# A change to a kernel

A Trainium2 kernel in Tile. Each change is traced through the code before it is run; then its result is given, and at the end why.

## The inputs

The reference program's inputs, by name, type and shape:

~~~text
x: float32 [8, 64, 64, 256]
L0_conv_w_qkv: float32 [256, 512]
L0_conv_b_qkv: float32 [512]
L0_conv_dw_kernel: float32 [3, 3, 256, 1]
L0_conv_dw_bias: float32 [256]
L0_conv_w_out: float32 [256, 256]
L0_conv_b_out: float32 [256]
L1_conv_wf: float32 [256, 32]
L1_conv_bf: float32 [32]
L1_conv_uf: float32 [1, 32]
L1_conv_wg: float32 [256, 32]
L1_conv_bg: float32 [32]
L1_conv_ug: float32 [1, 32]
L1_conv_wh: float32 [256, 32]
L1_conv_bh: float32 [32]
L1_conv_uh: float32 [1, 32]
L1_conv_wv: float32 [32, 256]
L1_conv_bv: float32 [256]
L1_conv_uv: float32 [1, 256]
L1_conv_gamma: float32 [1]
~~~

## The kernel

This version passes the check below. Parts that the changes do not touch are left out, as marked.

~~~python
from collections import defaultdict, deque
from contextlib import ExitStack
from functools import cache, partial
from types import SimpleNamespace
import concourse.bass as bass
import concourse.tile as tile
from concourse import mybir
from concourse._compat import with_exitstack
from concourse.masks import make_identity
F32 = mybir.dt.float32
I32 = mybir.dt.int32
AF = mybir.ActivationFunctionType
ALU = mybir.AluOpType
AX = mybir.AxisListType
P = 128
C = 256
H = W = 64
N = H * W
TB = 512
NB = N // TB
D = 32
NQ = P // D
L2_EPS = 1e-12
SUM_MAX, SUM_MIN = 1e20, 1e-20
def quad(r):
    return slice(r * D, (r + 1) * D)
HALVES = 2
QH = 5
AHEAD = 32
HV = (3, 6)
SCORES, VALUES, PROD, TURN, DRAIN = 0.96, 0.88, 0.86, 0.65, 0.11
EXP, EVICT, COPY, VIEW = 1.8, 0.62, 0.52, 0.42
ADD, NORM, SWISH, TAP, CONTEXT = 2.36, 2.5, 1.15, 0.77, 1.85
PE_LAG, LAG = 0.28, 0.1
SHUFFLE, LOAD, HALO = 8.0, 4.5, 2.6
class Task:
    def __init__(self, pieces, due=0, needs=(), after=(), ready=0, bank=False):
        self.pieces, self.due, self.ready = deque(pieces), due, ready
        self.needs, self.after, self.bank = list(needs), list(after), bank
        self.done, self.end, self.first = False, 0.0, None
    def begin(self):
        return max((n.end for n in self.needs), default=0.0)
    def work(self, engine):
        return sum(d for _, chain in self.pieces for e, d in chain if e == engine)
class Flow:
    def __init__(self):
        self.t = 0
        self.clock = dict(pe=0.0, act=0.0, dve=0.0)
        self.lanes = dict(pe=[], turn=[], act=[], dve=[], sp=[])
        self.open = None
        self.held = None
        self.exp_end = 0.0
    def add(self, lane, *args, **kw):
        task = Task(*args, **kw)
        task.lane = lane
        self.lanes[lane].append(task)
        return task
    def run(self, task):
        fn, chain = task.pieces.popleft()
        fn()
        now = task.begin()
        if task.lane == "sp":
            now = max(now, self.clock["pe"])
        for engine, took in chain:
            if engine in self.clock:
                now = max(now, self.clock[engine])
                self.clock[engine] = now + took
            now += took + (PE_LAG if engine == "pe" else LAG)
        task.end = now
        if task.bank:
            self.open = task if task.pieces else None
        if not task.pieces:
            task.done = True
            self.lanes[task.lane].remove(task)
    def require(self, *tasks):
        for task in tasks:
            while not task.done:
                self.require(*task.needs, *task.after)
                self.run(task)
    def waiting(self, lane):
        return [
            k
            for k in self.lanes[lane]
            if self.t >= k.ready
            and all(n.done for n in k.needs)
            and all(n.done for n in k.after)
            and (not k.bank or self.open in (None, k))
        ]
    def fill_pe(self, late):
        limit = self.exp_end + LAG - DRAIN
        begun = self.clock["pe"]
        while True:
            now = self.clock["pe"]
            tasks = [k for k in self.waiting("pe") if k.begin() <= now + 0.1]
            if not tasks:
                return
            if now == begun:
                total, rate = 0.0, 0.0
                soon = [k for k in self.lanes["pe"] + self.lanes["turn"] if k.due < self.t + AHEAD]
                for k in sorted(soon, key=lambda k: k.due):
                    total += k.work("pe")
                    rate = max(rate, total / max(1, k.due - self.t))
                goal = max(limit, begun + rate)
            for k in sorted(tasks, key=lambda k: (k is not self.open, k.due)):
                chain = dict(k.pieces[0][1])
                if k.due > self.t and "act" in chain:
                    evicted = max(self.clock["act"], now + chain["pe"] + PE_LAG) + chain["act"]
                    if evicted > late:
                        continue
                if now + chain["pe"] / 2 > goal and k.due > self.t:
                    continue
                self.run(k)
                break
            else:
                return
    def fill_act(self, late):
        while True:
            now = self.clock["act"]
            tasks = [
                k for k in self.waiting("act")
                if k.due <= self.t or max(now, k.begin()) + k.pieces[0][1][0][1] <= late
            ]
            if not tasks:
                return
            self.run(min(tasks, key=lambda k: k.due))
    def fill_dve(self):
        until = self.clock["pe"]
        while self.clock["dve"] < until:
            now = self.clock["dve"]
            tasks = self.waiting("dve")
            ready = [k for k in tasks if k.begin() <= now + 0.05]
            if ready:
                self.run(min(ready, key=lambda k: k.due))
                continue
            soon = min(tasks, key=lambda k: k.begin(), default=None)
            if soon is None or soon.begin() >= until:
                return
            self.run(soon)
    def step(self, scores, values):
        c = self.clock
        if scores:
            scores()
            c["pe"] = max(c["pe"] + DRAIN, self.exp_end + LAG) + SCORES
            c["act"] = max(c["act"], c["pe"] + PE_LAG) + EXP
            before, self.exp_end = self.exp_end, c["act"]
        else:
            before = self.exp_end
            c["pe"] = self.exp_end = max(c.values()) + 3.0
        for task in sorted(self.waiting("turn"), key=lambda k: k.due):
            if task.begin() <= c["pe"] + 0.1:
                self.run(task)
        if self.held:
            self.held()
            c["pe"] = max(c["pe"] + DRAIN, before + LAG) + VALUES
        self.held = values
        late = self.exp_end + LAG + DRAIN + SCORES + PE_LAG
        self.fill_act(late - 0.7)
        self.fill_pe(late)
        self.fill_act(late)
        self.fill_dve()
        for task in self.waiting("sp"):
            if task.due <= self.t:
                self.run(task)
        self.t += 1
    def drain(self):
        while any(self.lanes.values()) or self.held:
            self.step(None, None)
def part_of(n, terms):
    w = TB // HALVES
    return n % terms, slice(n // terms * w, (n // terms + 1) * w)
def product(nc, out, lhsT, rhs, start=True, stop=True):
    for r in range(lhsT.shape[1] // D):
        nc.tensor.matmul(out[quad(r), :], lhsT=lhsT[:, quad(r)], rhs=rhs, start=start, stop=stop)
@with_exitstack
def tile_attention_blocks(
    ctx: ExitStack,
    tc: tile.TileContext,
    xT: bass.AP,
    w_qkv: bass.AP,
    b_qkv: bass.AP,
    dw: bass.AP,
    dw_bias: bass.AP,
    w_out: bass.AP,
# ... lines 184 to 192 left out
):
    nc = tc.nc
    B = xT.shape[0]
    PSUM = bass.MemoryType.PSUM
    const = ctx.enter_context(tc.tile_pool(name="const", bufs=1))
    ps_mm = ctx.enter_context(tc.tile_pool(name="ps_mm", bufs=2, space=PSUM))
    def mm_tile(name):
        return ps_mm.tile([P, TB], F32, tag="mm", name=name)
    ident = const.tile([P, P], F32, name="ident")
    make_identity(nc, ident)
    ones = const.tile([P, P], F32, name="ones")
    nc.gpsimd.memset(ones, 1.0)
    wqkv_sb = const.tile([P, 2, 2 * C], F32, name="wqkv_sb")
    nc.sync.dma_start(out=wqkv_sb, in_=w_qkv.rearrange("(k p) m -> p k m", p=P))
    bqkv_sb = const.tile([P, 4], F32, name="bqkv_sb")
    nc.sync.dma_start(out=bqkv_sb, in_=b_qkv)
    dw_sb = const.tile([P, 2, 9], F32, name="dw_sb")
    nc.scalar.dma_start(out=dw_sb, in_=dw)
    nc.vector.tensor_scalar_mul(dw_sb, dw_sb, 1.0 / 6.0)
    dwb_sb = const.tile([P, 2], F32, name="dwb_sb")
    nc.scalar.dma_start(out=dwb_sb, in_=dw_bias)
    wout_sb = const.tile([P, 2, C], F32, name="wout_sb")
    nc.scalar.dma_start(out=wout_sb, in_=w_out.rearrange("(k p) m -> p k m", p=P))
    nc.vector.tensor_scalar_mul(wout_sb, wout_sb, 1.0 / 6.0)
    wcomb = const.tile([P, 2, 3 * D], F32, name="wcomb")
    bcomb = const.tile([P, 2], F32, name="bcomb")
    wv_sb = const.tile([P, NQ, C], F32, name="wv_sb")
    nc.gpsimd.memset(wv_sb, 0.0)
    bias_o = const.tile([P, 2], F32, name="bias_o")
    def second_layer_weights():
        prep_ctx = ExitStack()
        prep = prep_ctx.enter_context(tc.tile_pool(name="prep", bufs=2))
        def rows(ap, n, name):
            t = prep.tile([P, n], F32, name=name, bufs=1)
            nc.scalar.dma_start(out=t, in_=ap.to_broadcast([P, n]))
            return t
# ... lines 229 to 231 left out
        raw = prep.tile([P, 2, 3, D], F32, name="raw", bufs=1)
# ... lines 233 to 236 left out
        bout_c = prep.tile([P, 2], F32, name="bout_c", bufs=1)
        nc.scalar.dma_start(out=bout_c, in_=b_out)
        bv_c = prep.tile([P, 2], F32, name="bv_c", bufs=1)
        nc.scalar.dma_start(out=bv_c, in_=bv)
        b_raw = prep.tile([P, 2], F32, name="b_raw", bufs=1)
        nc.scalar.dma_start(out=b_raw, in_=bfgh)
        wv_raw = prep.tile([P, C], F32, name="wv_raw", bufs=1)
        for r in range(NQ):
            nc.scalar.dma_start(out=wv_raw[quad(r), :], in_=wv)
        def rsqrt_of(total, name):
            t = prep.tile([P, 1], F32, tag="sn_t", name=f"{name}_t")
            nc.vector.tensor_scalar_max(t, total, L2_EPS)
            nc.scalar.activation(t, t, AF.Sqrt)
            r = prep.tile([P, 1], F32, tag="sn_r", name=f"{name}_r")
            nc.vector.reciprocal(r, t)
            return r
        def inv_sigma(name, w3, u_r, kp):
            kc, n = len(w3), w3[0].shape[1]
            prod = prep.tile([P, C], F32, tag="sn_p", name=f"{name}_p")
# ... lines 256 to 258 left out
            a = prep.tile([P, 2], F32, tag="sn_a", name=f"{name}_a")
            nc.vector.tensor_reduce(a[:kp, :kc], pv, AX.X, ALU.add)
            a2 = prep.tile([P, 2], F32, tag="sn_a2", name=f"{name}_a2")
# ... lines 262 to 266 left out
            ss = prep.tile([P, 1], F32, tag="sn_s", name=f"{name}_s")
            nc.vector.tensor_reduce(ss, pa[:, :kc], AX.X, ALU.add)
            ra = rsqrt_of(ss, f"{name}_a")
            va = prep.tile([P, 2], F32, tag="sn_v", name=f"{name}_v")
            nc.vector.tensor_scalar_mul(va[:kp, :kc], a[:kp, :kc], ra[:kp])
            vb = prep.tile([P, 2, P], F32, tag="sn_vb", name=f"{name}_vb")
# ... lines 273 to 279 left out
            bs = prep.tile([P, C], F32, tag="sn_b", name=f"{name}_b")
# ... lines 281 to 286 left out
            sg = prep.tile([P, 1], F32, tag="sn_g", name=f"{name}_g")
            nc.vector.tensor_reduce(sg, prod[:, :n], AX.X, ALU.add)
            inv = prep.tile([P, 1], F32, tag="sn_i", name=f"{name}_i")
# ... lines 290 to 295 left out
        woutT = prep.tile([P, 2, C], F32, name="woutT", bufs=1)
# ... lines 297 to 315 left out
        for z, names in enumerate(((0, 1, 0, 1), (2, 2, 2, 2))):
            for r, name in enumerate(names):
                for k in range(2):
                    nc.tensor.matmul(
                        pb[quad(r), z : z + 1],
                        lhsT=fgh[:, k, quad(name)],
                        rhs=bout_c[:, k : k + 1],
                        start=(k == 0),
# ... lines 324 to 327 left out
        for r in range(NQ):
            nc.vector.tensor_scalar(
                wv_sb[quad(r), r, :], wv_raw[quad(r), :], inv[quad(r)], gam[quad(r)],
                ALU.mult, ALU.mult,
            )
# ... lines 333 to 335 left out
    seen = [const.tile([P, 2 * NB + 2, TB // D], F32, name=f"seen{i}") for i in range(2)]
    for t in seen:
        nc.gpsimd.memset(t, 1.0)
    def attention(images, load_x, out_rows, exact):
        pools = ExitStack()
        sfx = "e" if exact else ""
        out_bufs = 1 if exact else 2
        state = pools.enter_context(tc.tile_pool(name=f"state{sfx}", bufs=1))
        xpool = pools.enter_context(tc.tile_pool(name=f"xpool{sfx}", bufs=2))
        work = pools.enter_context(tc.tile_pool(name=f"work{sfx}", bufs=2))
        dram = pools.enter_context(
            tc.tile_pool(name=f"dram{sfx}", bufs=2, space=bass.MemoryType.DRAM)
        )
        ptp = pools.enter_context(tc.tile_pool(name=f"ptp{sfx}", bufs=3))
        ps_sc = pools.enter_context(tc.tile_pool(name=f"ps_sc{sfx}", bufs=1, space=PSUM))
        ps_av = pools.enter_context(tc.tile_pool(name=f"ps_av{sfx}", bufs=1, space=PSUM))
        qv = state.tile([P, NB, TB], F32, name="qv")
        kv = state.tile([P, NB, TB], F32, name="kv")
        act = [state.tile([P, 2, TB], F32, name=f"act{i}") for i in range(NB)]
        f4 = state.tile([P, N], F32, name="f4")
        gq = state.tile([P, 2, TB], F32, name="gq")
        h_sb = state.tile([P, N // P, D], F32, name="h_sb")
        all_scores = ps_sc.tile([P, NQ, TB], F32, name="s_all")
        def sc_tile(name):
            return all_scores
        def weights_of(sc, name, scale):
            pt = ptp.tile([P, NQ, TB], F32, tag="pt", name=name)
            nc.scalar.activation(pt, sc, AF.Exp, scale=scale)
            return pt
        def reciprocals(pz, rt, name):
            zt = work.tile([P, TB], F32, tag="zt", name=f"zt_{name}", bufs=1)
            nc.vector.transpose(zt, pz)
            z = zt.rearrange("p (b j) -> p b j", j=D)[:, :, 0]
            nc.vector.reciprocal(rt, z)
            rr = work.tile([P, TB], F32, tag="rr", name=f"rr_{name}", bufs=1)
            nc.vector.transpose(
                rr.rearrange("p (b j) -> p b j", j=D),
                rt.unsqueeze(2).to_broadcast([P, TB // D, D]),
            )
            return rr
        def negated_rows(negm, name):
            pm = mm_tile(f"pm_{name}")
            for r in range(NQ):
                for c in range(4):
                    nc.tensor.matmul(
                        pm[r * D : r * D + 1, c * P : (c + 1) * P],
                        lhsT=negm[:, c, r : r + 1],
                        rhs=ident,
                        start=True,
                        stop=True,
                    )
            nm = work.tile([P, TB], F32, tag="nm", name=f"nm_{name}", bufs=1)
            for r in range(NQ):
                row = slice(r * D, r * D + 1)
                nc.vector.tensor_copy(nm[row, :], pm[row, :])
            return nm
        def image(b):
            hv, qh, kh, kn, xt, vs, part = {}, {}, {}, {}, {}, {}, {}
            @cache
            def recs():
                return work.tile(
                    [P, 2 * NB + 2, TB // D], F32, tag="recs", name=f"recs_{b}", bufs=out_bufs
                )
            def note():
                for t, op in zip(seen, (ALU.max, ALU.min)):
                    nc.vector.tensor_tensor(t, t, recs(), op)
            def load(i):
                xt[i] = xpool.tile([P, 2, TB], F32, tag="x", name=f"x_{b}_{i}")
                nc.sync.dma_start(out=xt[i], in_=load_x(b, i))
            def project(i, m, n):
# ... lines 406 to 413 left out
                if n < 2 * HALVES - 1:
                    return
                bias = bqkv_sb[:, m : m + 1]
                if m == 0:
                    qh[i] = work.tile([P, TB], F32, tag="qh", name=f"qh_{b}_{i}", bufs=QH)
# ... lines 419 to 431 left out
                elif m == 2:
                    kh[i] = work.tile([P, TB], F32, tag="kh", name=f"kh_{b}_{i}", bufs=QH)
                    nc.scalar.activation(kh[i], pq, AF.Identity, bias=bias)
                else:
                    kn[i] = work.tile([P, TB], F32, tag="kn", name=f"kn_{b}_{i}", bufs=1)
# ... lines 437 to 443 left out
            def swish(i, half):
                k = (kn if half else kh)[i]
                t = work.tile([P, TB], F32, tag="relu", name=f"kt_{b}_{i}_{half}")
                nc.vector.tensor_scalar(t, k, 3.0, -3.0, ALU.min, ALU.max)
                v = state.tile(
# ... lines 449 to 463 left out
                if i:
                    before = hv[i - 1, half]
                    nc.gpsimd.tensor_copy(before[:, 9, 1 : W + 1], v[:, 1, 1 : W + 1])
                    nc.gpsimd.tensor_copy(v[:, 0, 1 : W + 1], before[:, 8, 1 : W + 1])
            def conv(i, half, taps):
                o = act[i][:, half, :].rearrange("p (r w) -> p r w", w=W)
                for tap in taps:
                    src = hv[i, half][:, tap // 3 : tap // 3 + 8, tap % 3 : tap % 3 + W]
                    wt = dw_sb[:, half, tap : tap + 1]
                    if tap == 0:
                        nc.scalar.activation(
                            o, src, AF.Identity, bias=dwb_sb[:, half : half + 1], scale=wt
                        )
                    else:
                        nc.vector.scalar_tensor_tensor(o, src, wt, o, ALU.mult, ALU.add)
            def sources(kind, i):
                return (qv[:, i, :], kv[:, i, :]) if kind else (qh[i], kh[i])
            def values(kind, i):
                k = sources(kind, i)[1]
                pt = mm_tile(f"pv_{b}_{kind}_{i}")
                for c in range(4):
                    cols = slice(c * P, (c + 1) * P)
                    product(nc, pt[:, cols], k[:, cols], ident)
                vs[kind, i] = work.tile([P, 4, P], F32, tag="vs", name=f"vs_{b}_{kind}_{i}")
                nc.scalar.copy(vs[kind, i], pt.rearrange("p (c d) -> p c d", c=4))
            def window_unit(kind, i):
                nm = f"{b}_{'hv'[kind]}{i}"
                u = {}
                def maxima():
                    q, k = sources(kind, i)
                    negm = work.tile([P, 4, NQ], F32, tag="negm", name=f"negm_{nm}")
                    for c in range(4):
                        sc = sc_tile(f"sm_{nm}_{c}")
                        for r in range(NQ):
                            nc.tensor.matmul(
                                sc[:, r, :], lhsT=q[quad(r), c * P : (c + 1) * P],
                                rhs=k[quad(r), :], start=True, stop=True,
                            )
                        nc.vector.tensor_reduce(negm[:, c, :], sc, AX.X, ALU.max, negate=True)
                    u["nm"] = negated_rows(negm, nm)
                def scores(c):
                    q, k = sources(kind, i)
                    if exact and c == 0:
                        maxima()
                    sc = sc_tile(f"s_{nm}_{c}")
                    for r in range(NQ):
                        nc.tensor.matmul(
                            sc[:, r, :], lhsT=k[quad(r), c * P : (c + 1) * P],
                            rhs=q[quad(r), :], start=True, stop=not exact,
                        )
                        if exact:
                            row = slice(r * D, r * D + 1)
                            nc.tensor.matmul(
                                sc[:, r, :], lhsT=ones[row, :], rhs=u["nm"][row, :],
                                start=False, stop=True,
                            )
                    u[c] = weights_of(sc, f"p_{nm}_{c}", D**-0.5)
                def weighted(c):
                    if c == 0:
                        u["num"] = ps_av.tile([P, TB], F32, tag="num", name=f"num_{nm}")
                    for r in range(NQ):
                        nc.tensor.matmul(
                            u["num"][quad(r), :], lhsT=vs[kind, i][:, c, quad(r)],
                            rhs=u[c][:, r, :], start=(c == 0), stop=(c == 3),
                        )
                def add():
                    u["acc"] = work.tile([P, NQ, TB], F32, tag="acc", name=f"acc_{nm}", bufs=1)
                    nc.vector.tensor_add(u["acc"], u.pop(0), u.pop(1))
                def sums(z):
                    if z == "acc":
                        u["sum"] = ps_av.tile([P, TB], F32, tag="sum", name=f"sum_{nm}")
                    pt = u.pop(z)
                    for r in range(NQ):
                        nc.tensor.matmul(
                            u["sum"][quad(r), :], lhsT=ones[:, :D], rhs=pt[:, r, :],
                            start=(z == "acc"), stop=(z == 3),
                        )
                def release():
                    u["num_sb"] = work.tile(
                        [P, TB], F32, tag="nums" if kind else "ctxh", name=f"nums_{nm}"
                    )
                    nc.scalar.copy(u["num_sb"], u["num"])
                def norm():
# ... lines 547 to 550 left out
                    if kind:
                        u["ctx"] = work.tile([P, NQ, P], F32, tag="shuf", name=f"shuf_{nm}")
                        via = dram.tile([P, NQ, P], F32, tag="via", name=f"via_{nm}")
                        nc.sync.dma_start(out=via, in_=num.rearrange("p (j c) -> p j c", j=4))
                        for j in range(4):
                            nc.sync.dma_start(
                                out=u["ctx"][quad(j), :, :],
                                in_=via.rearrange("(r d) j c -> d j r c", d=D)[:, j],
                            )
                def context():
                    a = act[i][:, kind, :]
                    if kind:
                        av = a.rearrange("p (s h m) -> p h s m", s=8, h=4)
                        ctx = u["ctx"].rearrange("p h (s m) -> p h s m", s=8)
                    else:
                        av, ctx = a, u["ctx"]
                    nc.vector.tensor_tensor(av, ctx, av, ALU.add)
                    r = work.tile([P, TB], F32, tag="relu", name=f"ct_{nm}")
                    nc.vector.tensor_scalar(r, a, 3.0, 0.0, ALU.add, ALU.max)
                    nc.vector.scalar_tensor_tensor(a, r, 6.0, a, ALU.min, ALU.mult)
                return SimpleNamespace(
                    steps=4, scores=scores, weighted=weighted, add=add, sums=sums,
                    release=release, norm=norm, context=context,
                )
            def fgh_tile(name):
                return work.tile([P, TB], F32, tag="fgh", name=f"{name}_{b}")
            def project_fg(p, n):
# ... lines 578 to 592 left out
                for i in (2 * p, 2 * p + 1):
                    z = i % 2 * 2
                    for r in range(NQ):
                        nc.sync.dma_start(out=f4[quad(r), i * TB : (i + 1) * TB], in_=t[quad(z)])
                    nc.sync.dma_start(out=gq[quad(i % NQ), i // NQ, :], in_=t[quad(z + 1)])
            def project_h(z, n):
                if n == 0:
# ... lines 600 to 602 left out
                for r in range(NQ):
                    nc.tensor.matmul(
                        pf[quad(r), cols],
                        lhsT=wcomb[:, k, quad(2)],
                        rhs=act[z * NQ + r][:, k, cols],
                        start=(k == 0), stop=(k == 1),
                    )
# ... lines 610 to 612 left out
            def turn_h(z):
                ph = mm_tile(f"ph_{b}_{z}")
                for c in range(4):
                    cols = slice(c * P, (c + 1) * P)
                    nc.tensor.transpose(ph[:, cols], part["ht", z][:, cols], ident)
                nc.vector.tensor_copy(
                    h_sb[:, z * 16 : (z + 1) * 16, :].rearrange("p (r c) d -> p c r d", c=4),
                    ph.rearrange("p (c r d) -> p c r d", c=4, d=D),
                )
            def global_unit(z):
                nm = f"{b}_l{z}"
                u = {}
                def maxima():
                    m = work.tile([P, 4, NQ, NB], F32, tag="max", name=f"max_{nm}", bufs=1)
                    for c in range(4):
                        for i in range(NB):
                            sc = sc_tile(f"sm_{nm}_{c}_{i}")
                            for r in range(NQ):
                                nc.tensor.matmul(
                                    sc[:, r, :],
                                    lhsT=gq[quad(r), z, c * P : (c + 1) * P],
                                    rhs=f4[quad(r), i * TB : (i + 1) * TB],
                                    start=True, stop=True,
                                )
                            nc.vector.tensor_reduce(m[:, c, :, i], sc, AX.X, ALU.max)
                    negm = work.tile([P, 4, NQ], F32, tag="negm", name=f"negm_{nm}")
                    nc.vector.tensor_reduce(negm, m, AX.X, ALU.max, negate=True)
                    u["nm"] = negated_rows(negm, nm)
                def scores(c):
                    if exact and c == 0:
                        maxima()
                    sc = sc_tile(f"s_{nm}_{c}")
                    for r in range(NQ):
                        nc.tensor.matmul(
                            sc[:, r, :], lhsT=f4[quad(r), c * P : (c + 1) * P],
                            rhs=gq[quad(r), z, :], start=True, stop=not exact,
                        )
                        if exact:
                            row = slice(r * D, r * D + 1)
                            nc.tensor.matmul(
                                sc[:, r, :], lhsT=ones[row, :], rhs=u["nm"][row, :],
                                start=False, stop=True,
                            )
                    u[c] = weights_of(sc, f"p_{nm}_{c}", 1.0)
                def weighted(c):
                    if c == 0:
                        u["num"] = ps_av.tile([P, TB], F32, tag="num", name=f"num_{nm}")
                    for r in range(NQ):
                        nc.tensor.matmul(
                            u["num"][quad(r), :], lhsT=h_sb[:, c, :], rhs=u[c][:, r, :],
                            start=(c == 0), stop=(c == 4 * NB - 1),
                        )
                def add(c):
                    if c == 1:
                        u["acc"] = work.tile([P, NQ, TB], F32, tag="acc", name=f"acc_{nm}", bufs=1)
                        nc.vector.tensor_add(u["acc"], u.pop(0), u.pop(1))
                    else:
                        nc.vector.tensor_add(u["acc"], u["acc"], u.pop(c))
                def release():
                    u["num_sb"] = work.tile([P, TB], F32, tag="nums", name=f"nums_{nm}")
                    nc.scalar.copy(u["num_sb"], u["num"])
                def sums():
                    u["sum"] = ps_av.tile([P, TB], F32, tag="sum", name=f"sum_{nm}")
                    for r in range(NQ):
                        nc.tensor.matmul(
                            u["sum"][quad(r), :], lhsT=ones[:, :D], rhs=u["acc"][:, r, :],
                            start=True, stop=True,
                        )
                def norm():
                    rr = reciprocals(u["sum"], recs()[:, 2 * NB + z, :], nm)
                    nc.vector.tensor_mul(u["num_sb"], u["num_sb"], rr)
                    if z and not exact:
                        note()
                def result(r, m, n):
# ... lines 687 to 689 left out
                    po = part["o", j, m]
                    rows = slice(m * P, (m + 1) * P)
                    k, cols = part_of(n, 3)
                    product(
                        nc,
                        po[:, cols],
                        wv_sb[:, r, rows] if k == 2 else wout_sb[:, k, rows],
                        u["num_sb"][:, cols] if k == 2 else act[j][:, k, cols],
                        k == 0,
                        k == 2,
                    )
                    if n == 3 * HALVES - 1:
                        ot = work.tile([P, TB], F32, tag="ot", name=f"ot_{nm}_{r}_{m}", bufs=out_bufs)
                        nc.scalar.activation(ot, po, AF.Identity, bias=bias_o[:, m : m + 1])
                        nc.sync.dma_start(out=out_rows(b, m)[:, j * TB : (j + 1) * TB], in_=ot)
                return SimpleNamespace(
                    steps=4 * NB, scores=scores, weighted=weighted, add=add,
                    release=release, sums=sums, norm=norm, result=result,
                )
            return SimpleNamespace(
                load=load, project=project, swish=swish, conv=conv, values=values,
                project_fg=project_fg, project_h=project_h, turn_h=turn_h,
# ... lines 712 to 714 left out
        flow = Flow()
        ims = [image(b) for b in images]
        units, t = [], 0
        def place(u, kind):
            nonlocal t
            u.t, u.kind = t, kind
            units.append(u)
            t += u.steps
# ... lines 723 to 738 left out
        def in_turn(tag, task):
            task.after += last_users[tag][-1:]
        def weights_ready(t):
            task = Task([])
            task.done, task.step = True, t
            weights[t] = task
            return task
        weights = {}
        for u in units:
# ... lines 748 to 768 left out
            else:
                acc = flow.add(
                    "dve", [(u.add, [("dve", ADD)])], u.t + 2, w[:2], ready=u.t + 2
                )
                in_turn("acc", acc)
                sums = []
                for z, need, due in (("acc", acc, 4), (2, w[2], 5), (3, w[3], 6)):
                    sums.append(
                        flow.add(
                            "pe", [(partial(u.sums, z), [("pe", PROD)])], u.t + due,
                            [need], sums[-1:], ready=u.t + due - 1,
                        )
                    )
# ... lines 782 to 785 left out
                total = sums[2]
            u.released = flow.add("act", [(u.release, [("act", COPY)])], e, ready=e)
            shuffle = [("dma", SHUFFLE)] if u.kind == "v" else []
            u.normed = flow.add(
                "dve", [(u.norm, [("dve", NORM), *shuffle])], e + 2, [total, u.released], ready=e
            )
            last_users["sum"].append(u.normed)
        queues = defaultdict(list)
        def two_behind(tag, first, *last):
            queue = queues[tag]
            if len(queue) > 1:
                first.after += queue[-2]
            queue.append(last)
        loads = []
        def load(im, i, *tasks):
            task = flow.add("sp", [(partial(im.load, i), [("dma", LOAD)])], 0)
            if len(loads) > 1:
                task.after += loads[-2]
            loads.append(tasks)
            for k in tasks:
                k.needs.append(task)
        def product_pieces(f, n, *end):
            pieces = [(partial(f, k), [("pe", PROD / HALVES)]) for k in range(n * HALVES)]
            pieces[-1] = (pieces[-1][0], [("pe", PROD / HALVES), *end])
            return pieces
        for n, im in enumerate(ims):
            last = ims[n - 1] if n else None
            h, v, l = im.h, im.v, im.l
            near, far, sw, cv, pv = {}, {}, {}, {}, {}
            im.near, im.far = near, far
            for i in range(NB):
                u = h[i]
                after = [near[i - 1, 0], near[i - 1, 2]] if i else []
                after += [sw[i - QH, 0], pv[0, i - QH]] if i >= QH else []
                ready = max(0, (last.l[0].t if last else u.t) - 4)
                for m in (0, 2):
                    near[i, m] = flow.add(
                        "pe", product_pieces(partial(im.project, i, m), 2, ("act", EVICT)),
                        u.t - 1, [], after, ready, True,
                    )
                pv[0, i] = flow.add(
                    "pe", [(partial(im.values, 0, i), [("pe", PROD), ("act", COPY)])], u.t,
                    [near[i, 2]], [], max(0, u.t - 3), True,
                )
                for m in (1, 3):
                    after = [sw[i - 1, 1]] if m == 3 and i else []
                    ready, due = (last.l[0].t, last.l[0].t + 5 * i + 9 + 12 * (i >= HV[1])) if last else (0, u.t + 1)
                    end = (("act", 2 * (VIEW if m == 1 else EVICT)),)
                    far[i, m] = flow.add(
                        "pe", product_pieces(partial(im.project, i, m), 2, *end), due,
                        [], after, ready, True,
                    )
                for half in range(2):
                    due = u.t + 2 if not half else (last.l[0].t + 5 * i + 10 + 12 * (i >= HV[1])) if last else u.t + 6
                    sw[i, half] = flow.add(
                        "dve", [(partial(im.swish, i, half), [("dve", SWISH), ("dma", HALO)])],
                        due, [far[i, 3] if half else near[i, 2]],
                        [sw[k, half] for k in (i - 1,) if i]
                        + ([cv[i - HV[half], half]] if i >= HV[half] else []),
                    )
                    for k in [i - 1] * (i > 0) + [i] * (i == NB - 1):
                        due = (h[k].t if not half else v[k].t) + 8
                        tap = flow.add(
                            "act", [(partial(im.conv, k, half, (0,)), [("act", EVICT)])],
                            due - 5, [sw[k, half], sw[i, half]],
                            last.results[k] if last else [],
                        )
                        taps = [
                            (partial(im.conv, k, half, (q,)), [("dve", TAP)]) for q in range(1, 9)
                        ]
                        cv[k, half] = flow.add("dve", taps, due, [tap])
            for i in range(NB):
                pv[1, i] = flow.add(
                    "pe", [(partial(im.values, 1, i), [("pe", PROD), ("act", COPY)])], v[i].t,
                    [far[k, 3] for k in range(NB)], [], v[i].t - 3, True,
                )
            context = {}
            for kind, us in enumerate((h, v)):
                for i, u in enumerate(us):
                    context[kind, i] = flow.add(
                        "dve", [(u.context, [("dve", CONTEXT)])], u.t + (12 if kind else 10),
                        [cv[i, kind], u.normed],
# ... lines 868 to 870 left out
            for kind, k in (("f", 0), ("f", 1), ("h", 0), ("f", 2), ("f", 3), ("h", 1)):
# ... lines 872 to 880 left out
                else:
                    due = l[0].t + 16 * k - 1
                    ph[k] = flow.add(
                        "pe", product_pieces(partial(im.project_h, k), 2, ("act", EVICT)),
                        due, [context[z, i] for z in range(2) for i in range(4 * k, 4 * k + 4)],
                        after, 0, True,
                    )
                    order.append(ph[k])
                    turned[k] = flow.add(
                        "turn", [(partial(im.turn_h, k), [("pe", TURN), ("dve", TAP)])], due + 1, [ph[k]]
                    )
            for z, u in enumerate(l):
                for r in range(NQ):
                    im.results[z * NQ + r] = [
                        flow.add(
                            "pe", product_pieces(partial(u.result, r, m), 3, ("act", EVICT)),
                            u.t + u.steps + (12 + 4 * r if z else 6 + 6 * r) + 2 * m, [u.normed], [], 0, True,
                        )
                        for m in range(2)
# ... lines 900 to 908 left out
            for z, u in enumerate(l):
                u.values = []
                u.used = [k for r in range(NQ) for k in im.results[z * NQ + r]]
            if exact:
                l[0].ahead = {0: [*order, *turned.values()]}
        for k, u in enumerate(units):
# ... lines 915 to 918 left out
        for n, im in enumerate(ims):
            for i in range(QH if n else 0, NB):
                more = [] if n else [im.far[i, 1], im.far[i, 3]]
                load(im, i, im.near[i, 0], im.near[i, 2], *more)
            if n + 1 < len(ims):
                nxt = ims[n + 1]
                load(nxt, 0, nxt.near[0, 0], nxt.near[0, 2])
                for i in range(NB):
                    load(nxt, i, nxt.far[i, 1], nxt.far[i, 3])
                    if i < QH - 1:
                        load(nxt, i + 1, nxt.near[i + 1, 0], nxt.near[i + 1, 2])
        def unit_scores(u, c):
            if u.kind:
                flow.require(*u.ahead.get(c, ()), *readers.pop(u.t + c - 3, ()))
            u.scores(c)
            if u.kind:
                weights[u.t + c].end = max(
                    flow.clock["act"], max(flow.clock["pe"], flow.exp_end) + SCORES + PE_LAG
                ) + EXP + LAG
        def unit_values(u, c, last):
            if c == 0 and u.kind:
                flow.require(*u.values, *([last.released] if last and last.kind else []))
            u.weighted(c)
        with tc.manual_schedule():
            last = None
            for u in units:
                for c in range(u.steps):
                    flow.step(partial(unit_scores, u, c), partial(unit_values, u, c, last))
                last = u
            flow.drain()
        pools.close()
    xv = xT.rearrange("b (k p) n -> b p k n", p=P)
    ov = out.rearrange("(b m p) n -> b m p n", m=2, p=P)
    attention(
        range(B),
        lambda b, i: xv[b, :, :, i * TB : (i + 1) * TB],
        lambda b, m: ov[b, m],
        exact=False,
    )
    check = ctx.enter_context(tc.tile_pool(name="check", bufs=1))
    lim = check.tile([P, 2], F32, name="lim")
    nc.vector.tensor_reduce(lim[:, 0:1], seen[0], AX.XY, ALU.max)
    nc.vector.tensor_reduce(lim[:, 1:2], seen[1], AX.XY, ALU.min)
    nc.vector.tensor_single_scalar(lim[:, 0:1], lim[:, 0:1], SUM_MAX, ALU.is_le)
    nc.vector.tensor_single_scalar(lim[:, 1:2], lim[:, 1:2], SUM_MIN, ALU.is_ge)
    good = mm_tile("good")
    nc.tensor.matmul(good[0:1, 0:2], lhsT=ones[:, 0:1], rhs=lim, start=True, stop=True)
    total = check.tile([1, 1], F32, name="total")
    nc.vector.tensor_reduce(total, good[0:1, 0:2], AX.X, ALU.add)
    flag = check.tile([1, 1], I32, name="flag")
    nc.vector.tensor_copy(flag, total)
    fine = nc.values_load(flag[0:1, 0:1], min_val=0, max_val=2 * P)
    with tc.If(fine < 2 * P):
        with tc.For_i(0, B) as b:
            attention(
# ... lines 974 to 977 left out
                lambda b, m: out[bass.ds(b * C + m * P, P), :],
                exact=True,
            )
def kernel(**inputs):
# ... lines 982 to 985 left out
    B = a["x"].shape[0]
    def columns(v, n):
        return v.reshape(n, P).T
    laid = {
        "xT": a["x"].reshape(B, N, C).transpose(0, 2, 1),
# ... lines 991 to 1008 left out
    for name, v in laid.items():
        v = np.ascontiguousarray(v)
        arrays[f"in_{name}"] = v
        args.append(
            nc.dram_tensor(f"in_{name}", v.shape, mybir.dt.from_np(v.dtype), kind="ExternalInput").ap()
        )
    args.append(nc.dram_tensor("out_0", (B * C, N), F32, kind="ExternalOutput").ap())
# ... lines 1016 to 1021 left out
~~~

## The check

Each version is built for the chip and then run in the instruction-level simulator with its race detector on. The run must end, and the outputs must be finite and agree with the reference within bounds. A version can fail by a data race, a semaphore race, a deadlock, NaN or inf, wrong values, a read of memory that it has not written, or a refusal by the build. The simulator fills memory that was never written with NaN and refuses most reads of bytes that still belong to an earlier tile. Tile gives a tile its slot at its first write; tiles of one tag take their slots in the order in which the code first writes them, while other ready work may be reordered; a deadlock over slots is found when the kernel is built.

## Change 1, to the kernel above

~~~diff
--- before.py
+++ after.py
@@ -29,7 +29,7 @@
 AHEAD = 32
 HV = (3, 6)
 SCORES, VALUES, PROD, TURN, DRAIN = 0.96, 0.88, 0.86, 0.65, 0.11
-EXP, EVICT, COPY, VIEW = 1.8, 0.62, 0.52, 0.42
+EXP, EVICT, COPY, VIEW = 1.88, 0.62, 0.52, 0.42
 ADD, NORM, SWISH, TAP, CONTEXT = 2.36, 2.5, 1.15, 0.77, 1.85
 PE_LAG, LAG = 0.28, 0.1
 SHUFFLE, LOAD, HALO = 8.0, 4.5, 2.6
@@ -87,7 +87,7 @@
             and (not k.bank or self.open in (None, k))
         ]
     def fill_pe(self, late):
-        limit = self.exp_end + LAG - DRAIN
+        limit = self.exp_end + LAG - DRAIN - SCORES / 2
         begun = self.clock["pe"]
         while True:
             now = self.clock["pe"]
@@ -140,8 +140,8 @@
         c = self.clock
         if scores:
             scores()
-            c["pe"] = max(c["pe"] + DRAIN, self.exp_end + LAG) + SCORES
-            c["act"] = max(c["act"], c["pe"] + PE_LAG) + EXP
+            c["pe"] = max(c["pe"] + DRAIN, self.exp_end + LAG - SCORES / 2) + SCORES
+            c["act"] = max(c["act"], c["pe"] - SCORES / 2 + PE_LAG) + EXP
             before, self.exp_end = self.exp_end, c["act"]
         else:
             before = self.exp_end
@@ -153,7 +153,7 @@
             self.held()
             c["pe"] = max(c["pe"] + DRAIN, before + LAG) + VALUES
         self.held = values
-        late = self.exp_end + LAG + DRAIN + SCORES + PE_LAG
+        late = self.exp_end + LAG + DRAIN + PE_LAG
         self.fill_act(late - 0.7)
         self.fill_pe(late)
         self.fill_act(late)
@@ -168,6 +168,8 @@
 def part_of(n, terms):
     w = TB // HALVES
     return n % terms, slice(n // terms * w, (n // terms + 1) * w)
+def halves():
+    return [slice(n * TB // 2, (n + 1) * TB // 2) for n in range(2)]
 def product(nc, out, lhsT, rhs, start=True, stop=True):
     for r in range(lhsT.shape[1] // D):
         nc.tensor.matmul(out[quad(r), :], lhsT=lhsT[:, quad(r)], rhs=rhs, start=start, stop=stop)
@@ -360,7 +362,8 @@
             return all_scores
         def weights_of(sc, name, scale):
             pt = ptp.tile([P, NQ, TB], F32, tag="pt", name=name)
-            nc.scalar.activation(pt, sc, AF.Exp, scale=scale)
+            for half in halves():
+                nc.scalar.activation(pt[:, :, half], sc[:, :, half], AF.Exp, scale=scale)
             return pt
         def reciprocals(pz, rt, name):
             zt = work.tile([P, TB], F32, tag="zt", name=f"zt_{name}", bufs=1)
@@ -506,17 +509,18 @@
                     if exact and c == 0:
                         maxima()
                     sc = sc_tile(f"s_{nm}_{c}")
-                    for r in range(NQ):
-                        nc.tensor.matmul(
-                            sc[:, r, :], lhsT=k[quad(r), c * P : (c + 1) * P],
-                            rhs=q[quad(r), :], start=True, stop=not exact,
-                        )
-                        if exact:
-                            row = slice(r * D, r * D + 1)
+                    for half in halves():
+                        for r in range(NQ):
                             nc.tensor.matmul(
-                                sc[:, r, :], lhsT=ones[row, :], rhs=u["nm"][row, :],
-                                start=False, stop=True,
+                                sc[:, r, half], lhsT=k[quad(r), c * P : (c + 1) * P],
+                                rhs=q[quad(r), half], start=True, stop=not exact,
                             )
+                            if exact:
+                                row = slice(r * D, r * D + 1)
+                                nc.tensor.matmul(
+                                    sc[:, r, half], lhsT=ones[row, :], rhs=u["nm"][row, half],
+                                    start=False, stop=True,
+                                )
                     u[c] = weights_of(sc, f"p_{nm}_{c}", D**-0.5)
                 def weighted(c):
                     if c == 0:
@@ -642,17 +646,18 @@
                     if exact and c == 0:
                         maxima()
                     sc = sc_tile(f"s_{nm}_{c}")
-                    for r in range(NQ):
-                        nc.tensor.matmul(
-                            sc[:, r, :], lhsT=f4[quad(r), c * P : (c + 1) * P],
-                            rhs=gq[quad(r), z, :], start=True, stop=not exact,
-                        )
-                        if exact:
-                            row = slice(r * D, r * D + 1)
+                    for half in halves():
+                        for r in range(NQ):
                             nc.tensor.matmul(
-                                sc[:, r, :], lhsT=ones[row, :], rhs=u["nm"][row, :],
-                                start=False, stop=True,
+                                sc[:, r, half], lhsT=f4[quad(r), c * P : (c + 1) * P],
+                                rhs=gq[quad(r), z, half], start=True, stop=not exact,
                             )
+                            if exact:
+                                row = slice(r * D, r * D + 1)
+                                nc.tensor.matmul(
+                                    sc[:, r, half], lhsT=ones[row, :], rhs=u["nm"][row, half],
+                                    start=False, stop=True,
+                                )
                     u[c] = weights_of(sc, f"p_{nm}_{c}", 1.0)
                 def weighted(c):
                     if c == 0:
@@ -817,7 +822,7 @@
                 u = h[i]
                 after = [near[i - 1, 0], near[i - 1, 2]] if i else []
                 after += [sw[i - QH, 0], pv[0, i - QH]] if i >= QH else []
-                ready = max(0, (last.l[0].t if last else u.t) - 4)
+                ready = max(0, (last.l[0].t if last else u.t) - 4, h[i - QH].t + 4 if i >= QH else 0)
                 for m in (0, 2):
                     near[i, m] = flow.add(
                         "pe", product_pieces(partial(im.project, i, m), 2, ("act", EVICT)),
@@ -933,7 +938,7 @@
             u.scores(c)
             if u.kind:
                 weights[u.t + c].end = max(
-                    flow.clock["act"], max(flow.clock["pe"], flow.exp_end) + SCORES + PE_LAG
+                    flow.clock["act"], max(flow.clock["pe"], flow.exp_end) + SCORES / 2 + PE_LAG
                 ) + EXP + LAG
         def unit_values(u, c, last):
             if c == 0 and u.kind:
~~~

### Trace

1. The hunks in order.
 - `EXP` goes from 1.8 to 1.88, a planning number of `Flow`.
 - `fill_pe`, `step` and `late` use `SCORES / 2` or drop `SCORES`. This can change the order in which tasks are emitted.
 - `halves()` is new and gives slices 0:256 and 256:512.
 - `weights_of` uses two ACT instructions into one `pt` tile (tag `pt`, bufs 3), reading `all_scores`, four PSUM banks.
 - The window `scores` uses eight matmuls of 256 columns instead of four of 512, with the exact ones doubled likewise.
 - The global `scores` does the same with `f4` and `gq`.
 - `near` tasks get a later `ready`, which bears on tags `qh` and `kh` (bufs `QH` = 5).
 - The estimate `weights[...].end` uses `SCORES / 2`.

2. Geometry. `all_scores` is `[P, NQ, TB]` F32, and one `r` is 512 × 4 = 2048 bytes, exactly one bank. `sc[:, 0, 0:256]` is the first 1 KiB of bank 0 and `sc[:, 0, 256:512]` the second. For n=0 the slice is 0:256, for n=1 it is 256:512, so all 512 columns are written. Each output stays in one bank. The moving operands `q[quad(r), half]`, `gq[quad(r), z, half]` and `u["nm"][row, half]` have 256 columns in each half, matching the output. Loop order is half 0 r=0..3, then half 1 r=0..3.

3. Does `start=True` on half 1 destroy half 0? The PSUM page of the Trainium skill states that a first matmul clears bits over the whole 2 KiB bank, not data. In the normal path `stop=not exact` is True and nothing accumulates onto half 0 later, so its data remains. In the exact path the order for r=0 is start into 0:256, then `start=False` with `ones[row, :]` into 0:256, and only after r=1..3 start into 256:512. The half-0 pair is finished when its bits are cleared. The second pair finds its own bits set by its own start. Nothing is lost.

4. Row tiles. The operands at `quad(r)` begin at partition 32r, so row tile r writes bank r. The exact addition begins at partition 32r too. Half 1 returns to bank r from the same row tile r. Two different row tiles therefore never write one bank, in `maxima` either, where `sc[:, r, :]` keeps the pairing.

5. The sharp question is the bank conflict between ACT reading half 0 and PE writing half 1 of the same bank. The PSUM page of the Trainium skill says disjoint columns of one bank still collide. The changed clock, `c["pe"] - SCORES / 2 + PE_LAG`, plans exactly this overlap. The emitted order is eight matmuls, then `activation(pt[:, :, 0:256], sc[:, :, 0:256])`, then the second half. All of these address one tensor, `all_scores`, and Tile tracks accesses of two engines within a tensor per bank, not per byte. The first activation thus waits for the last matmul into banks 0 to 3, including half 1. In the other direction, the next step's half-0 matmul into bank 0 waits for both activations. The planned overlap does not happen, so the model is optimistic, and the accesses are ordered.

6. `pt`. The first activation takes the slot and writes columns 0:256 of all four `r`. The second fills 256:512. Readers `weighted`, `add` and `sums` come later and read `[:, r, :]`, all of which the two writes cover. The operand `[P, 4, 256]` with a row step of 512 elements is an ordinary three-dimensional F32 pattern, with dim 0 the partitions. Slot reuse is still guarded by `readers.pop(u.t + c - 3, ())` before `u.scores(c)`.

7. Names. `half` is local in `weights_of` and in both `scores`; the `half` of `swish` and `conv` is a parameter of other functions. `halves` is a module function and does not touch `HALVES`. In `fill_pe`, `goal` is set on the first trip, since `now == begun` there.

8. Does the new ordering break slot rotation? Order is decided by clocks, while `needs`, `after` and `ready` keep it legal. For `qh`, tile i takes the slot of tile i-5, whose readers include `h[i-5].scores(0..3)`. The `after` list names `sw[i - QH, 0]` and `pv[0, i - QH]`, but not those scores. With an earlier image, the old `ready` was only `last.l[0].t - 4`, the same for every i, so this term alone did not hold near 5 behind the scores of h 0. The new term `h[i - QH].t + 4` holds it until step t+4. The last scores are emitted in step t+3, at the head of `step`. For i=5, 6 and 7 the bound is the end of h 0, h 1 and h 2. For i<5 in a later image, the old slots belong to the last image's h 3..7, before its `l[0]`.

9. Could the later `ready` starve anything? `require` does not test `ready`, so a unit that needs `near[i, 0]` can force it. `h[i]` is placed after `h[i-5]`, provided the left-out placement keeps h in order. Loads for near 5..7 wait on `loads[-2]` tasks, whose order is unchanged. No new `after` edge is added, so no new cycle among tasks arises.

10. Other rotating tags. `mm` has two slots and `self.open` permits one unfinished bank task in `waiting`. `acc` goes through `in_turn`. `x` goes through `loads[-2]`. `kn` carries `sw[i-1, 1]` within an image. `act` is protected from the next image by `last.results[k]` on the tap. All are edges rather than times. The `after` lists for `fgh` and `f4` and several `two_behind` calls are in left-out lines and cannot be judged.

11. `drain` raises `c["pe"]` to 3.0 past the latest clock each step and increases `t`; due dates pass, so delayed tasks still run. The smaller `late` and `limit` only postpone tasks until `k.due <= self.t`, after which the tests in `fill_pe` and `fill_act` let them through.

12. Weighing. No certain fault was found. The riskiest new access is ACT reading columns 0:256 of a bank whose other half PE writes; bank-level ordering within the one tensor `all_scores` closes it. The next risk is a slot deadlock from shifted emission in a tag whose guard is out of view; the printed `ready` term closes the visible case. The forecast is that the version passes, with a slot deadlock as the likeliest way to be wrong.

Verdict before the run: it passes the check (chance of passing: 76 in 100).

### Result

The version deadlocked.

~~~text
DeadlockException: Deadlock detected!
Tile pv_1_0_4_5479 (needed by I-5480, InstMatmult from kernel.py::175) is waiting for a slot of tag 'mm' of pool 'ps_mm' (bufs=2); all of that tag's slots are held by po_0_l1_0_0_5208, po_0_l1_0_1_5405.
If the tiles on a line above must be live at the same time, raise bufs= for their tag or give some of them another tag.
  line 1021, in kernel: with tile.TileContext(nc) as tc:
~~~

## Trying a fix

The message says that `pv_1_0_4` needs an `mm` slot while `po_0_l1_0_0` and `po_0_l1_0_1` hold both. A `po` tile is freed only after the eviction in the last of its six pieces, so both results were unfinished when `pv` was emitted. `waiting` allows one open bank task, but `require` ignores `self.open`, and `run` then sets it to None when the forced bank task ends. The first `po` is forgotten, the second may start, and a forced `values` finds no slot. Likely `near[4, *]` was forced first; those edges are left out. No single line is the slip: the smaller `limit` and `late` most likely set it off by postponing pieces. A repair can finish the open task before forcing another; `require` covers every forced bank task.

~~~diff
--- before.py
+++ after.py
@@ -77,4 +77,6 @@
             while not task.done:
                 self.require(*task.needs, *task.after)
+                if task.bank and self.open not in (None, task):
+                    self.require(self.open)
                 self.run(task)
     def waiting(self, lane):
~~~

An open task has its `needs` and `after` done, so the new call only emits its remaining pieces, including the eviction, and cannot recurse further. Then at most one bank task is unfinished, and a forced one finds a free `mm` slot. The order of emission moves a little: an eviction may come earlier, which could expose another tag guarded only by times or left-out edges. No tile or space is added, so passing is likely. Chance of passing: 79 in 100.

The patched version passed the check.

The pass confirms that, with the open bank task finished before a forced one, the build no longer runs out of slots; the patched version was not run on a chip. It does not show which task was forced first: `near[4, *]` rests on left-out lines, and the part of the timing is inferred. The patch cures the fault and keeps the change whole. It gives up the freedom to leave an open task's pieces and eviction for later when another bank task is forced.

## Why change 1 failed

Tag `mm` has `bufs=2`, and, beyond the `needs` and `after` edges that join some of them, only `self.open` keeps bank tasks apart. In this build a slot whose last reader was emitted after the tile that waited for it did not come free. This comes from the code and the message. In the passing kernel the same `require` stands, and only the emission order protected it.

On a chip. The build stops while the instructions are being ordered, so no program exists and nothing reaches a chip.

The trace in hindsight. Step 10 closed the tag that failed: "`mm` has two slots and `self.open` permits one unfinished bank task in `waiting`." It was assumed that every bank task goes through `waiting`. Step 9 had already noted that "`require` does not test `ready`", yet did not ask whether it tests `open`; in the failing version the loop goes from `self.require(*task.needs, *task.after)` straight to `self.run(task)`. Reading `run` next would have shown that a forced task also erases the record of the one it interrupts.

Step 10's "All are edges rather than times" is therefore false for `mm`: no printed edge leads from the task of `pv_1_0_4` to either `result` of image 0. Step 8's "`needs`, `after` and `ready` keep it legal" fails for the same reason, since for these tasks only `self.open` did, and a forced task skips it along with `ready`. Step 11's "only postpone" was treated as harmless, although postponing can leave tiles half built. Step 12 did name a slot deadlock as the next risk, but placed it in a tag whose guard is out of view, while this guard was printed.

To carry over. When a change shifts a planner's clocks or limits, take every path that can start a task holding a pool slot and check that each honours the guard on open tiles, unless edges or enough slots keep that path safe. Where neither does, a guard tested in the ordinary path and skipped, or overwritten, in the forced path protects only by timing.
